# Layer norm, softmax attention and gated low-rank experts with a residual projection

A Trainium2 kernel in raw Bass, and a series of changes to it. Each change is traced through the code, then its result is given.

The kernel runs three phases in turn: `project_inputs` normalises `x` and forms queries, keys, values and gated expert activations, `attend` runs 32 attention heads, and `project_output` applies the last matrix and adds `x` and the bias. Projections and scores use a high and a low part of each operand, so a packed head takes three blocks of 32 rows in `kp[s]` and `qp[s]`. Row `PACK`, which is 96, carries ones against the negated row maximum. In `attend` the tensor engine makes scores for the maxima (`scores`), transposed scores (`scores_t`) and value products, the scalar engine takes exponentials, the vector engine reduces maxima, the gpsimd engine adds tiles for the row sums, and the sync engine reloads the three key and query slots. Within a phase, every order between engines is a hand-written semaphore count.

## The inputs

The reference program's inputs, by name, type and shape:

~~~text
L0_attn_x: float32 [1, 2048, 1024]
L0_attn_attn_qkvw: float32 [1024, 3072]
L0_attn_attn_qkvb: float32 [3072]
L0_attn_attn_ow: float32 [1024, 1024]
L0_attn_attn_ob: float32 [1024]
L0_ffn_A_w: float32 [512, 1024]
L0_ffn_B_w: float32 [1024, 512]
L0_ffn_Wq_w: float32 [16, 1024]
L0_ffn_keys: float32 [64, 16]
~~~

## The kernel

This version passes the check below. Parts that the changes do not touch are left out, as marked.

~~~python
from contextlib import ExitStack
import concourse.bass as bass
from concourse import mybir
F32 = mybir.dt.float32
F32R = mybir.dt.float32r
ALU = mybir.AluOpType
ACT = mybir.ActivationFunctionType
AX_X = mybir.AxisListType.X
P = 128
T = 2048
D = 1024
HEADS = 32
HD = D // HEADS
SCALE = HD ** -0.5
EPS = 1e-5
KT = D // P
TT = T // P
NQ = 512
QB = T // NQ
CHUNK = NQ // P
EXPERTS = 64
RANK = 8
BOTTLENECK = EXPERTS * RANK
ROUTER = 16
SCALING = 2.0
LOWEST = -3.0e38
ROUTER_BLOCK = 0
QK_BLOCKS = 2 * D // P
Z_BLOCKS = BOTTLENECK // P
Z0 = 1 + QK_BLOCKS
BLOCKS = Z0 + Z_BLOCKS
WROW = KT * P + 1
V_TILES = 8
V_GROUPS = (D // NQ) * (TT // V_TILES)
V_STEPS = V_GROUPS * KT
V_SLOTS = 4
PACK = 3 * HD
BASE_TILE = 0
CHAIN_TILES = [3, 6, 9, 12, 14]
POOL_TILES = [1, 2, 4, 5, 7, 8, 10, 11, 13, 15]
POOL_ORDER = [2, 3, 4, 5, 6, 7, 8, 9, 10, 11, 12, 13, 15, 14]
LAST_CHAIN_TILES = [3, 6, 9]
LAST_POOL_TILES = [1, 2, 4, 5, 7, 8, 10]
LAST_POOL_ORDER = [2, 3, 4, 5, 6, 7, 8, 9, 10]
LAST_ONES_TILES = [11, 12, 13, 14, 15]
LAST = HEADS - 1
SLOTS = 3
RING = 8
LEAD = 4
TRANSPOSED_AT = TT - LEAD + 1
WIDE_FROM = (HEADS - 2, TT - LEAD)
SUMS_AT, RECIPROCAL_AT = 6, 9
OUT_KT = KT + Z_BLOCKS
READY_KT = OUT_KT - 1
FIRST_KT = 4
EARLY = 6
def wait(eng, sem, value):
    if isinstance(value, int) and value <= 0:
        return
    eng.wait_ge(sem, value)
def project_inputs(nc, x, wcat, wv, vb, keys_t, qk_scr, v_scr, gate_scr, cz_scr, ehi, qk0, part_max0):
    with ExitStack() as ctx:
        def sb(name, shape, dt=F32):
            return ctx.enter_context(nc.sbuf_tensor(name, shape, dt))
        def sem(name):
            return ctx.enter_context(nc.semaphore(name))
        xhi = sb("xhi", [P, KT, T], F32R)
        xlo = sb("xlo", [P, KT, T], F32R)
        wraw = sb("wraw", [P, 2, WROW])
        whi = sb("whi", [P, 2, KT * P], F32R)
        wlo = sb("wlo", [P, 2, KT * P], F32R)
        elo = sb("elo", [P, 2, T])
        stage = sb("stage", [P, 2 * T])
        ident = sb("ident", [P, P])
        keys = sb("keys", [ROUTER, EXPERTS])
        vbias = sb("vbias", [P, D])
        stats = sb("stats", [P, CHUNK, 2, 6])
        mv = sb("mv", [P, CHUNK, 2])
# ... lines 79 to 83 left out
        ps = ctx.enter_context(nc.psum_tensor("ps_a", [P, 8, NQ], F32))
# ... lines 85 to 137 left out
        def quarter(blk, nb):
            return 4 * blk + nb + 1
        def product(blk, nb):
            return 2 * nb + blk + 1 if isinstance(blk, int) and blk < 2 else quarter(blk, nb)
        def hi_count(blk, nb):
            return 4 * blk + nb - 3
        def v_slot(w, n):
            r = n % V_SLOTS
            return w[:, 1 - r // 2, r % 2 * NQ:(r % 2 + 1) * NQ]
# ... lines 147 to 152 left out
        QK_STORED = 32 * QK_BLOCKS // 2
        V_STORED = 16 * V_GROUPS
# ... lines 155 to 158 left out
        def pair(i):
            return [(u, 2 * i + u + 1) for u in range(2)]
        qp0, kp0 = (qk0[:, u, :] for u in range(2))
        def maxima0(q):
            return [divmod(n, QB) for n in range(5 * (q - 2), min(5 * (q - 1), QB * TT))] if q >= 2 else []
        def bank0(t, b):
            return 4 + (QB * t + b) % 4
        block = ctx.enter_context(nc.Block())
        @block.sync
        def _(sp):
            def load_w(blk, slot):
                sp.dma_start(wraw[:, slot, :], wcat[bass.ds(blk, 1), :, :].rearrange("a p n -> (a p) n")) \
                    .then_inc(w_loaded[slot], 16)
            def load_gates(b, u):
                for r in range(RANK):
                    sp.dma_start(gates[r::RANK, u, :], gate_scr[16 * b:16 * b + 16, :]) \
                        .then_inc(gates_loaded[u], 16)
            def store_qk(blk, u):
                row = (blk - 1) * P
                for part, ev in ((0, ehi), (1, elo)):
                    sp.dma_start(qk_scr[part, bass.ds(row, P), :], ev[:, u, :]).then_inc(stored[u], 16)
            for t in range(CHUNK):
                sp.dma_start(x_in[:, t, :], x[t * P:(t + 1) * P, :]).then_inc(x_loaded[t], 16)
# ... lines 182 to 185 left out
            with sp.Fori(1, QB) as c:
                for t in range(CHUNK):
                    sp.wait_ge(xn_ready, CHUNK * c + t - CHUNK + 1)
                    sp.dma_start(x_in[:, t, :], x[bass.ds((CHUNK * c + t) * P, P), :]).then_inc(x_loaded[t], 16)
            sp.wait_ge(wlo_done, 1)
            load_w(2, 0)
            def after_qk(i):
# ... lines 193 to 205 left out
            def store_v(q):
# ... lines 207 to 209 left out
                sp.dma_start(v_scr[t * P:(t + CHUNK) * P, half * NQ:(half + 1) * NQ].rearrange("(j p) c -> p j c", p=P),
                             v_out[:, CHUNK * (q % 2):CHUNK * (q % 2 + 1), :]).then_inc(stored[q % 2], 16)
            for u, blk in pair(QK_BLOCKS // 2 - 1):
                sp.wait_ge(lo_done, quarter(blk, 3))
# ... lines 214 to 216 left out
            for n in range(V_SLOTS, V_STEPS):
                sp.wait_ge(vlo_done, n - V_SLOTS + 1)
                load_v(n)
                if n == V_SLOTS + 1:
# ... lines 221 to 223 left out
                if n == V_SLOTS + 3:
                    for u in range(2):
                        sp.wait_ge(stored[u], QK_STORED)
                    for row, dst in ((0, qp0), (D, kp0)):
                        for r, hl in enumerate((0, 0, 1) if row == 0 else (0, 1, 0)):
# ... lines 229 to 233 left out
            for u in range(2):
                sp.wait_ge(vlo_done, V_STEPS - 2 + 2 * u)
                load_w(Z0 + u, (u + 1) % 2)
            for q in range(2 * V_GROUPS - 4, 2 * V_GROUPS):
                store_v(q)
            for b in range(Z_BLOCKS):
                blk, u = Z0 + b, b % 2
                sp.wait_ge(lo_done, quarter(blk, 3))
                for half in range(2):
                    c = slice(half * T // 2, (half + 1) * T // 2)
                    sp.dma_start(cz_scr[b * P:(b + 1) * P, c], elo[:, u, c]).then_inc(stored[u], 16)
                if blk + 2 < BLOCKS:
                    load_w(blk + 2, (u + 1) % 2)
                    load_gates(b + 2, u)
            sp.wait_ge(neg0_ready, 1)
            sp.dma_start(qp0[PACK:PACK + 1, :].bitcast(F32), neg_max0[:, :]).then_inc(negmax0_loaded, 16)
            sp.wait_ge(negmax0_loaded, 16)
            for u in range(2):
                sp.wait_ge(stored[u], QK_STORED + V_STORED + 32 * Z_BLOCKS // 2)
        @block.gpsimd
        def _(pool):
            pool.memset(ident[:, :], 0.0).then_inc(ident_done, 1)
            pool.wait_ge(ident_done, 1)
            pool.affine_select(out=ident[:, :], in_=ident[:, :], compare_op=ALU.not_equal, fill=1.0,
                               base=0, pattern=[[-1, P]], channel_multiplier=1).then_inc(ident_done, 1)
            def split(blk, slot):
                pool.wait_ge(whi_done, blk + 1)
                pool.tensor_tensor(wlo[:, slot, :], wraw[:, slot, 0:KT * P], whi[:, slot, :].bitcast(F32),
                                   ALU.subtract).then_inc(wlo_done, 1)
            split(0, 0)
            with pool.Fori(0, QK_BLOCKS // 2) as i:
                for u, blk in pair(i):
                    split(blk, (u + 1) % 2)
            for n in range(V_STEPS):
                pool.wait_ge(vhi_done, n + 1)
                pool.tensor_tensor(v_slot(wlo, n), v_slot(wraw, n), v_slot(whi, n).bitcast(F32), ALU.subtract) \
                    .then_inc(vlo_done, 1)
            for blk in range(Z0, BLOCKS):
                split(blk, blk % 2)
            pool.wait_ge(wlo_done, BLOCKS)
            pool.wait_ge(stored[1], QK_STORED)
            pool.memset(kp0[PACK:PACK + 1, :].bitcast(F32), 1.0).then_inc(ones0_done, 1)
            pool.wait_ge(ones0_done, 1)
        @block.tensor
        def _(pe):
            pe.wait_ge(ident_done, 2)
            def transpose_x(c, half):
                for t in (2 * half, 2 * half + 1):
                    n = CHUNK * c + t
                    pe.wait_ge(xn_ready, n + 1)
                    wait(pe, xlo_done, n - 1)
                    for k in range(KT):
                        last = pe.transpose(ps[:, 4 + 2 * (t % 2) + k // 4, (k % 4) * P:(k % 4 + 1) * P],
                                            xn[:, t, k * P:(k + 1) * P], ident[:, :])
                    last.then_inc(xt_ready, 1)
            def project(slot, nb):
                n = 0
                tk = bass.ds(nb * NQ, NQ)
# ... lines 292 to 298 left out
            def qk_block(u, blk):
                pe.wait_ge(wlo_done, blk + 1)
                for nb in range(QB):
                    wait(pe, lo_done, quarter(blk - 1, nb))
                    project((u + 1) % 2, nb)
            def first_block(blk, c):
                pe.wait_ge(wlo_done, blk + 1)
                if blk == 0:
                    pe.wait_ge(xhi_done, CHUNK * (c + 1))
# ... lines 308 to 334 left out
            for n in range(V_STEPS):
                g, k = divmod(n, KT)
                pe.wait_ge(vlo_done, n + 1)
                for j in range(V_TILES):
                    if k == 0 and g >= 1:
# ... lines 340 to 343 left out
                    for i, (xx, w) in enumerate(((xhi, whi), (xlo, whi), (xhi, wlo))):
                        last = pe.matmul(ps[:, j, :], xx[:, k, t * P:(t + 1) * P], v_slot(w, n),
                                         start=(k == 0 and i == 0), stop=(k == KT - 1 and i == 2))
                    if k == KT - 1:
                        last.then_inc(v_ready, 1)
                if k < KT - 1:
                    last.then_inc(v_ready, 1)
            def maximum0(t, b):
                n = QB * t + b
                if n == 0:
                    pe.wait_ge(kq0_loaded, 16 * 6)
                    pe.wait_ge(v_taken, V_TILES * V_GROUPS)
                wait(pe, max0_free, n - 3)
                pe.matmul(ps[:, bank0(t, b), :], qp0[0:PACK, t * P:(t + 1) * P], kp0[0:PACK, b * NQ:(b + 1) * NQ],
                          start=True, stop=True).then_inc(max0_ready, 1)
            for z in range(Z_BLOCKS):
                blk = Z0 + z
                pe.wait_ge(wlo_done, blk + 1)
                for nb in range(QB):
                    if z == 0:
                        pe.wait_ge(v_taken, V_TILES * (V_GROUPS - 1) + nb + 1)
                    else:
                        pe.wait_ge(lo_done, quarter(blk - 1, nb))
                    left0 = maxima0(QB * z + nb)
# ... lines 368 to 381 left out
        def _(act):
            def round_w(blk, slot, loads):
                act.wait_ge(w_loaded[slot], 16 * loads)
                wait(act, mm_ready, product(blk - 2, 3) if not isinstance(blk, int) or blk >= 2 else 0)
                act.activation(whi[:, slot, :], wraw[:, slot, 0:KT * P], ACT.Copy).then_inc(whi_done, 1)
            def deviation(c, half):
                for t in (2 * half, 2 * half + 1):
# ... lines 389 to 406 left out
            def q_part(u, blk, nb):
                c = slice(nb * NQ, (nb + 1) * NQ)
                act.wait_ge(mm_ready, product(blk, nb))
                act.activation(ehi[:, u, c].bitcast(F32R), ps[:, nb, :], ACT.Identity,
                               bias=wraw[:, (u + 1) % 2, KT * P:WROW]).then_inc(hi_done, 1)
            def round_v(n):
                act.wait_ge(vw_loaded[n % V_SLOTS], 16 * (n // V_SLOTS + 1))
                if n < V_SLOTS:
                    act.wait_ge(mm_ready, product(Z0 - 2 + n // 2, 3))
                else:
                    act.wait_ge(v_ready, v_step(n - V_SLOTS))
                act.activation(v_slot(whi, n), v_slot(wraw, n), ACT.Copy).then_inc(vhi_done, 1)
            for u, blk in pair(0):
                for nb in range(QB):
# ... lines 421 to 426 left out
            with act.Fori(1, QK_BLOCKS // 2 - 1) as i:
                for u, blk in pair(i):
                    act.wait_ge(stored[u], 32 * i)
                    for nb in range(QB):
                        if nb == 1:
                            round_w(blk + 1, u, i + 2)
                        q_part(u, blk, nb)
            for u, blk in pair(QK_BLOCKS // 2 - 1):
                act.wait_ge(stored[u], 32 * (QK_BLOCKS // 2 - 1))
                for nb in range(QB):
                    if nb == 1 and u == 0:
# ... lines 438 to 449 left out
        def _(dve):
# ... lines 451 to 539 left out
            with dve.Fori(1, QK_BLOCKS // 2) as i:
                for u, blk in pair(i):
                    dve.wait_ge(stored[u], 32 * i)
                    rest(u, blk)
            dve.wait_ge(vbias_loaded, 16)
            for n in range(V_GROUPS * V_TILES):
                g, j = divmod(n, V_TILES)
                half = v_place(g)[0]
                dve.wait_ge(v_ready, v_tile(g, j))
                dve.wait_ge(stored[j // CHUNK], QK_STORED + 16 * g)
                dve.tensor_tensor(v_out[:, j, :], ps[:, j, :], vbias[:, half * NQ:(half + 1) * NQ], ALU.add) \
                    .then_inc(v_taken, 1)
            for b in range(Z_BLOCKS):
                blk, u = Z0 + b, b % 2
                dve.wait_ge(stored[u], QK_STORED + V_STORED + 32 * (b // 2))
                dve.wait_ge(gates_loaded[u], 16 * RANK * (b // 2 + 1))
                for nb in range(QB):
# ... lines 557 to 569 left out
def attend(nc, qk_scr, v_scr, recip_scr, cz_scr, w2, w_early, early_loaded, qk0, part_max0, craw, ready_loaded, tail):
    with ExitStack() as ctx:
        def sb(name, shape, dt=F32):
            return ctx.enter_context(nc.sbuf_tensor(name, shape, dt))
        def sem(name):
            return ctx.enter_context(nc.semaphore(name))
# ... lines 576 to 585 left out
        row_max = [sb(f"row_max{s}", [P, TT]) for s in range(2)]
        neg_max = [sb(f"neg_max{s}", [TT, P]) for s in range(2)]
        ones = sb("ones", [P, HD])
        ident = sb("ident_b", [P, P])
        ps = ctx.enter_context(nc.psum_tensor("ps_b", [P, 8, NQ], F32))
        ST_BANKS, RING_BANKS = 3, 4
        RING_BANK, PV_BANK = 3, 7
        ident_done = sem("b_ident_done")
        ones_done = sem("ones_done")
        kq_loaded = [sem(f"kq_loaded{s}") for s in range(SLOTS)]
        v_loaded = [sem(f"v_loaded{s}") for s in range(SLOTS)]
        negmax_loaded = [sem(f"negmax_loaded{s}") for s in range(SLOTS)]
        st_ready = sem("st_ready")
        exp_done = sem("exp_done")
        pv_done = sem("pv_done")
        pool_done = sem("pool_done")
        cleared = sem("cleared")
        chained = [sem("chained0"), sem("chained1")]
        mx_ready = sem("mx_ready")
        mx_free = sem("mx_free")
        rowmax_ready = sem("rowmax_ready")
# ... lines 607 to 609 left out
        sums_taken = sem("sums_taken")
        sums_spread = sem("sums_spread")
        recip_done = sem("recip_done")
        recip_stored = sem("recip_stored")
        recip_loaded = sem("recip_loaded")
        ctx_ready = sem("ctx_ready")
        ctx_stored = [sem("ctx_stored0"), sem("ctx_stored1")]
        def loads(h):
            return h // SLOTS + (1 if h % SLOTS else 0)
        def maxima_at(h, t):
            if h == 0:
                first, count = (6 * (t - 1), 6) if t < 6 else (30 + 5 * (t - 6), 5)
                return [(1 + n // 64, n // QB % TT, n % QB) for n in range(first, first + count)] if t else []
            hn, tn = (h + 1, t + LEAD) if t + LEAD < TT else (h + 2, t + LEAD - TT)
            return [(hn, tn, b) for b in range(QB)] if hn < HEADS else []
        ring_order = []
        for h in range(HEADS):
            for t in range(TT):
                ring_order += [("max", *u) for u in maxima_at(h, t)]
# ... lines 629 to 635 left out
        for u in ring_order:
            maxima_until.append(maxima_until[-1] + (u[0] == "max"))
            ready_until.append(ready_until[-1] + (u[0] != "sum"))
        def ring_bank(u):
            if u == ("sum", LAST, 0, 0):
                u = ("sum", LAST - 1, 0, 0)
            return RING_BANK + ring_place[u] % RING_BANKS
# ... lines 643 to 645 left out
        wide = [(first_wide + i) % ST_BANKS for i in range(ST_BANKS)] + unused
        def st_bank(n):
            if n < first_wide:
                return n % ST_BANKS
            return wide[(n - first_wide) % len(wide)]
# ... lines 651 to 656 left out
        def wait_ring(eng, u):
            if u == ("sum", LAST, 0, 0):
                eng.wait_ge(sums_taken, LAST)
                return
            n = ring_place[u] - RING_BANKS
            if n < 0:
                return
            kind, h = ring_order[n][:2]
            if kind == "max":
                eng.wait_ge(mx_free, maxima_until[n + 1])
            elif kind == "sum":
                eng.wait_ge(sums_taken, h + 1)
            else:
                eng.wait_ge(neg_ready, h)
        def pool_tiles(h):
            return LAST_POOL_TILES if h == LAST else POOL_TILES
# ... lines 673 to 680 left out
        def based(h, t):
            return t == BASE_TILE
        def slot(h, t):
            return ((TT - 1) * h + t - 1) % RING
        def tile(h, t):
# ... lines 686 to 695 left out
        def _(sp):
            def load_keys(h):
                s, row = h % SLOTS, h * HD + D
                for r, hl in enumerate((0, 1, 0)):
                    sp.dma_start(kp[s][r * HD:(r + 1) * HD, :].bitcast(F32), qk_scr[hl, row:row + HD, :]) \
                        .then_inc(kq_loaded[s], 16)
            def load_queries(h):
                s, row = h % SLOTS, h * HD
                for r, hl in enumerate((0, 0, 1)):
                    sp.dma_start(qp[s][r * HD:(r + 1) * HD, :].bitcast(F32), qk_scr[hl, row:row + HD, :]) \
                        .then_inc(kq_loaded[s], 16)
            def load_values(h):
                s = h % SLOTS
                sp.dma_start(vh[s][:, :, :], v_scr[:, h * HD:(h + 1) * HD].rearrange("(t p) c -> p t c", p=P)) \
                    .then_inc(v_loaded[s], 16)
            def load_negmax(h):
                s = h % SLOTS
                sp.wait_ge(neg_ready, h)
                sp.dma_start(qp[s][PACK:PACK + 1, :].bitcast(F32), neg_max[h % 2][:, :]).then_inc(negmax_loaded[s], 16)
            def invert_sums(h):
                sp.wait_ge(sums_taken, h + 1)
                for b in range(QB):
                    sp.dma_start(sums_q[b * HD:(b + 1) * HD, :], sums_b[b * HD:b * HD + 1, :]) \
                        .then_inc(sums_spread, 16)
                sp.wait_ge(recip_done, h + 1)
                sp.dma_start(recip_scr.rearrange("(p c) -> p c", p=P), recip_q[:, :]).then_inc(recip_stored, 16)
                sp.wait_ge(recip_stored, 16 * (h + 1))
                for b in range(QB):
                    sp.dma_start(recip_b[b * HD:(b + 1) * HD, :],
                                 recip_scr[b * NQ:(b + 1) * NQ].partition_broadcast(HD)).then_inc(recip_loaded, 16)
            def store_ctx(h):
                for b in range(QB):
                    sp.wait_ge(ctx_ready, h + 1)
                    sp.dma_start(cz_scr[BOTTLENECK + h * HD:BOTTLENECK + (h + 1) * HD, b * NQ:(b + 1) * NQ],
                                 out_ctx[h % 2][b * HD:(b + 1) * HD, :]).then_inc(ctx_stored[h % 2], 16)
            def load_ready_rows():
                for s in range(2):
# ... lines 733 to 746 left out
            for h in range(HEADS):
                if h >= 1:
                    sp.wait_ge(pv_done, TT * h)
                    if h + 2 < HEADS:
                        load_keys(h + 2)
                    if h >= 2:
                        store_ctx(h - 2)
                    if h == LAST:
                        load_ready_rows()
                    if h + 2 < HEADS:
                        sp.wait_ge(pv_done, TT * h + 4)
                        load_queries(h + 2)
                    invert_sums(h - 1)
                    if h + 2 < HEADS:
                        load_values(h + 2)
                if h < LAST:
                    load_negmax(h + 1)
            store_ctx(LAST - 1)
            for s in range(2):
                sp.wait_ge(ctx_stored[s], 16 * QB * (HEADS // 2 - (LAST % 2 == s)))
            sp.wait_ge(sums_taken, HEADS)
            for b in range(QB):
                sp.dma_start(sums_q[b * HD:(b + 1) * HD, :], sums_b[b * HD:b * HD + 1, :]).then_inc(last_spread, 16)
        @block.gpsimd
        def _(pool):
            pool.memset(ident[:, :], 0.0).then_inc(ident_done, 1)
            pool.wait_ge(ident_done, 1)
            pool.affine_select(out=ident[:, :], in_=ident[:, :], compare_op=ALU.not_equal, fill=1.0,
                               base=0, pattern=[[-1, P]], channel_multiplier=1).then_inc(ident_done, 1)
            pool.memset(ones[:, :], 1.0).then_inc(ones_done, 1)
            for s in range(1, SLOTS):
                pool.wait_ge(ones_done, s)
                pool.memset(kp[s][PACK:PACK + 1, :].bitcast(F32), 1.0).then_inc(ones_done, 1)
            pool.wait_ge(ones_done, SLOTS)
            def add(h, t):
                n = pool_tiles(h).index(t)
                acc = psum_p[h % 2]
                if n == 1:
                    wait(pool, sum_ready, h - 1)
                else:
                    pool.wait_ge(pool_done, pool_adds(h) + n - 1)
                pool.wait_ge(exp_done, 64 * h + 4 * t + 4)
                first = acc if n > 1 else tile(h, pool_tiles(h)[0])
                pool.tensor_tensor(acc[:, :], first[:, :], tile(h, t)[:, :], ALU.add).then_inc(pool_done, 1)
            def normalise(h):
                pool.wait_ge(raw_done, h + 1)
                pool.wait_ge(recip_loaded, 16 * QB * (h + 1))
                wait(pool, ctx_stored[h % 2], 16 * QB * (h // 2))
                pool.tensor_tensor(out_ctx[h % 2][:, :], raw_ctx[h % 3][:, :], recip_b[:, :], ALU.mult) \
                    .then_inc(ctx_ready, 1)
            def chain(h, t):
                if t == chain_tiles(h)[0]:
                    pool.wait_ge(pv_done, TT * h + BASE_TILE + 1)
                wait(pool, chained[h % 2], chain_count(h, t) - 16)
                pool.wait_ge(exp_done, 64 * h + 4 * t + 4)
                pool.sem_inc(cleared, 1)
                pool.dma_start(psum_q[h % 2][:, :], tile(h, t)[:, :], accum_op=ALU.add) \
                    .then_inc(chained[h % 2], 16)
            for h in range(HEADS):
                if h >= 2:
                    normalise(h - 2)
                for t in LAST_POOL_ORDER if h == LAST else POOL_ORDER:
                    if h == LAST and t == LAST_POOL_TILES[-1]:
                        normalise(LAST - 1)
                    if t in chain_tiles(h):
                        chain(h, t)
                    else:
                        add(h, t)
        @block.tensor
        def _(pe):
            def scores_t(h, t, b):
                n = 64 * h + 4 * t + b
                s = h % SLOTS
                if before_in_bank[n] is not None:
                    pe.wait_ge(exp_done, before_in_bank[n] + 1)
                elif n >= ST_BANKS:
                    pe.wait_ge(mx_free, all_maxima)
                pe.matmul(ps[:, st_bank(n), :], kp[s][0:PACK + 1, t * P:(t + 1) * P],
                          qp[s][0:PACK + 1, b * NQ:(b + 1) * NQ], start=True, stop=True).then_inc(st_ready, 1)
            def scores(hn, tn, b):
                s = hn % SLOTS
                u = ("max", hn, tn, b)
                wait_ring(pe, u)
                if tn == 0 and b == 0:
                    pe.wait_ge(kq_loaded[s], 16 * 6 * loads(hn))
                pe.matmul(ps[:, ring_bank(u), :], qp[s][0:PACK, tn * P:(tn + 1) * P],
                          kp[s][0:PACK, b * NQ:(b + 1) * NQ], start=True, stop=True).then_inc(mx_ready, 1)
            def transpose_max(h):
                u = ("flip", h, 0, 0)
                if h == 1:
                    pe.wait_ge(ident_done, 2)
                pe.wait_ge(rowmax_ready, h)
                wait_ring(pe, u)
                pe.transpose(ps[0:TT, ring_bank(u), 0:P], row_max[h % 2][:, :], ident[:, :]).then_inc(mx_ready, 1)
            def values(h, t):
                pe.wait_ge(exp_done, 64 * h + 4 * t + 4)
                if t == 0:
                    pe.wait_ge(v_loaded[h % SLOTS], 16 * (h // SLOTS + 1))
                    wait(pe, raw_done, h)
                for b in range(QB):
# ... lines 847 to 854 left out
            def sums(h):
# ... lines 856 to 859 left out
                pe.wait_ge(pool_done, pool_count(h, POOL_TILES[-1]))
                sum_of(ring_bank(u), psum_p[h % 2], False, True).then_inc(sum_ready, 1)
            def last_sums(t):
                u = ("sum", LAST, 0, 0)
# ... lines 864 to 886 left out
            for h in range(HEADS):
                if h >= 1:
                    pe.wait_ge(ones_done, SLOTS)
                    pe.wait_ge(negmax_loaded[h % SLOTS], 16 * loads(h))
                for t in range(TT):
                    step(h, t)
# ... lines 893 to 901 left out
            pe.wait_ge(pool_done, pool_count(LAST, LAST_POOL_TILES[-1]))
            sum_of(bank, psum_p[LAST % 2], False, True).then_inc(sum_ready, 1)
        @block.scalar
        def _(act):
            def take_raw(h):
                act.wait_ge(pv_done, TT * (h + 1))
                wait(act, ctx_ready, h - 2)
                act.activation(raw_ctx[h % 3][:, :], ps[:, PV_BANK, :], ACT.Copy).then_inc(raw_done, 1)
            def take_sums(h):
                act.wait_ge(sum_ready, h + 1)
                wait(act, sums_spread, 16 * QB * h)
                act.activation(sums_b[:, :], ps[:, ring_bank(("sum", h, 0, 0)), :], ACT.Copy).then_inc(sums_taken, 1)
            def wait_tile(h, t):
                if based(h, t):
                    wait(act, sum_ready, h - 1)
                    return
                if previous[h, t] is None:
                    return
                hp, tp = previous[h, t]
                act.wait_ge(pv_done, TT * hp + tp + 1)
                if tp in chain_tiles(hp):
                    act.wait_ge(chained[hp % 2], chain_count(hp, tp))
                elif tp in pool_tiles(hp):
                    act.wait_ge(pool_done, pool_count(hp, tp))
            for h in range(HEADS):
                for t in range(TT):
                    wait_tile(h, t)
                    for b in range(QB):
                        n = 64 * h + 4 * t + b
                        act.wait_ge(st_ready, n + 1)
                        act.activation(tile(h, t)[:, b * NQ:(b + 1) * NQ], ps[:, st_bank(n), :],
                                       ACT.Exp, scale=SCALE).then_inc(exp_done, 1)
                    if t == 0 and h >= 1:
                        take_raw(h - 1)
                    if t == SUMS_AT and h >= 1:
                        take_sums(h - 1)
            take_raw(LAST)
            take_sums(LAST)
        @block.vector
        def _(dve):
            def take_max(hn, tn, b):
                u = ("max", hn, tn, b)
                dve.wait_ge(mx_ready, ready_count(u))
                dve.tensor_reduce(part_max[hn % 2][:, tn, b:b + 1], ps[:, ring_bank(u), :], AX_X, ALU.max) \
                    .then_inc(mx_free, 1)
            def take_transposed(h):
                u = ("flip", h, 0, 0)
                if h >= 3:
                    dve.wait_ge(negmax_loaded[(h - 2) % SLOTS], 16 * loads(h - 2))
                dve.wait_ge(mx_ready, ready_count(u))
                dve.tensor_scalar(neg_max[h % 2][:, :].bitcast(F32R), ps[0:TT, ring_bank(u), 0:P], -1.0, None,
                                  ALU.mult).then_inc(neg_ready, 1)
            def reciprocal(h):
                dve.wait_ge(sums_spread, 16 * QB * (h + 1))
                wait(dve, recip_stored, 16 * h)
                dve.reciprocal(recip_q[:, :], sums_q[:, :]).then_inc(recip_done, 1)
            def row_maxima(h):
                dve.wait_ge(mx_free, 64 * h)
                dve.tensor_reduce(row_max[h % 2][:, :], part_max[h % 2][:, :, :], AX_X, ALU.max) \
                    .then_inc(rowmax_ready, 1)
            for h in range(HEADS):
                for t in range(TT):
                    for u in maxima_at(h, t):
                        take_max(*u)
                    if t == RECIPROCAL_AT and h >= 1:
                        reciprocal(h - 1)
                    if (h + 1, TT - 1, QB - 1) in maxima_at(h, t):
                        row_maxima(h + 1)
                    if t == TRANSPOSED_AT and h < LAST:
                        take_transposed(h + 1)
def project_output(nc, x, w2, bias, cz_scr, w_early, early_loaded, ehi, recip_scr, craw, ready_loaded, tail, out):
    with ExitStack() as ctx:
        def sb(name, shape, dt=F32):
            return ctx.enter_context(nc.sbuf_tensor(name, shape, dt))
        def sem(name):
            return ctx.enter_context(nc.semaphore(name))
# ... lines 978 to 985 left out
        ps = ctx.enter_context(nc.psum_tensor("ps_c", [P, 8, NQ], F32))
# ... lines 987 to 1003 left out
        PIECES = {0: [(0, FIRST_KT), (FIRST_KT, READY_KT), (READY_KT, OUT_KT)], 1: [(0, READY_KT), (READY_KT, OUT_KT)]}
# ... lines 1005 to 1014 left out
        def _(sp):
            def load(i, u):
                tok = bass.ds((2 * i + u) * P, P)
                sp.dma_start(craw[:, u, :, :], cz_scr[:, tok].rearrange("(k p) t -> p k t", p=P)) \
                    .then_inc(c_loaded[u], 16)
                sp.dma_start(xt[:, u, :], x[tok, :]).then_inc(x_loaded[u], 16)
            def load_w(k):
                sp.dma_start(w_late[:, k - EARLY, :], w2[k * P:(k + 1) * P, :]).then_inc(w_loaded[k - EARLY], 16)
            for k in range(EARLY, EARLY + 3):
                load_w(k)
            sp.wait_ge(last_recip, 1)
            sp.dma_start(recip_scr.rearrange("(p c) -> p c", p=P), recip_q[:, :]).then_inc(last_recip_stored, 16)
            load_w(EARLY + 3)
            sp.wait_ge(last_recip_stored, 16)
            for b in range(QB):
                sp.dma_start(recip_b[b * HD:(b + 1) * HD, :],
                             recip_scr[b * NQ:(b + 1) * NQ].partition_broadcast(HD)).then_inc(last_recip_loaded, 16)
            for k in range(EARLY + 4, OUT_KT):
                load_w(k)
            sp.wait_ge(last_ready, 1)
            for b in range(QB):
                sp.dma_start(cz_scr[BOTTLENECK + LAST * HD:BOTTLENECK + HEADS * HD, b * NQ:(b + 1) * NQ],
                             sums_b[b * HD:(b + 1) * HD, :]).then_inc(last_stored, 16)
            sp.wait_ge(last_stored, 16 * QB)
            for u in range(2):
                sp.dma_start(craw[:, u, READY_KT, :], cz_scr[READY_KT * P:OUT_KT * P, u * P:(u + 1) * P]) \
                    .then_inc(c_loaded[u], 16)
            sp.dma_start(ob[:, :], bias.partition_broadcast(P)).then_inc(ob_loaded, 16)
            for u in range(2):
                sp.dma_start(xt[:, u, :], x[u * P:(u + 1) * P, :]).then_inc(x_loaded[u], 16)
            with sp.Fori(0, TT // 2 - 1) as i:
                for u in range(2):
                    n = 2 * i + u + 1
                    sp.wait_ge(clo_done, n)
                    sp.wait_ge(res_ready, n)
                    load(i + 1, u)
                    sp.dma_start(out[bass.ds((2 * i + u) * P, P), :], res[:, u, :]).then_inc(out_stored[u], 16)
            for u in range(2):
                n = TT - 1 + u
                sp.wait_ge(res_ready, n)
                sp.dma_start(out[(n - 1) * P:n * P, :], res[:, u, :]).then_inc(out_stored[u], 16)
            for u in range(2):
                sp.wait_ge(out_stored[u], 16 * TT // 2)
        @block.gpsimd
        def _(pool):
            pool.wait_ge(last_recip_loaded, 16 * QB)
            pool.tensor_tensor(sums_b[:, :], raw_last[:, :], recip_b[:, :], ALU.mult).then_inc(last_ready, 1)
            pool.wait_ge(last_ready, 1)
            pool.wait_ge(ob_loaded, 16)
            with pool.Fori(0, TT // 2) as i:
                for u in range(2):
                    pool.wait_ge(x_loaded[u], 16 * (i + 1))
                    pool.tensor_tensor(xt[:, u, :], xt[:, u, :], ob[:, :], ALU.add).then_inc(xb_done, 1)
        @block.tensor
        def _(pe):
            def tile(i, u, first=False):
                if not first:
                    pe.wait_ge(chi_done, 2 * i + u + 1)
                    pe.wait_ge(clo_done, 2 * i + u + 1)
                wait(pe, res_ready, 2 * i + u - 1)
                n = 0
                for k in range(OUT_KT):
                    if first:
                        for n_piece, (k0, k1) in enumerate(PIECES[u]):
                            if k == k0:
                                pe.wait_ge(*piece_done(u, n_piece, chi_part, chi_done))
                                pe.wait_ge(*piece_done(u, n_piece, clo_part, clo_done))
                    if first and u == 0:
                        pe.wait_ge(whi_done, k + 1)
                        pe.wait_ge(wlo_done, k + 1)
                    for c, w in ((chi, whi), (chi, wlo), (clo, whi)):
                        for b in range(2):
                            last = pe.matmul(ps[:, 2 * u + b, :], c[:, u, k, :], w[:, k, b * NQ:(b + 1) * NQ],
                                             start=(n == 0), stop=(n == 3 * OUT_KT - 1))
                        n += 1
                last.then_inc(mm_ready, 1)
            tile(0, 0, True)
            tile(0, 1, True)
            with pe.Fori(1, TT // 2) as i:
                for u in range(2):
                    tile(i, u)
        @block.scalar
        def _(act):
            def split(i, u):
                act.wait_ge(c_loaded[u], 16 * (i + 1))
                wait(act, mm_ready, 2 * i + u - 1)
                act.activation(chi[:, u, :, :], craw[:, u, :, :], ACT.Copy).then_inc(chi_done, 1)
            def split_piece(u, piece):
                k0, k1 = PIECES[u][piece]
                act.wait_ge(ready_loaded[u] if k1 <= READY_KT else c_loaded[u], 16)
                act.activation(chi[:, u, k0:k1, :], craw[:, u, k0:k1, :], ACT.Copy) \
                    .then_inc(piece_done(u, piece, chi_part, chi_done)[0], 1)
            def split_w(k):
                act.wait_ge(early_loaded if k < EARLY else w_loaded[k - EARLY], 16)
                act.activation(whi[:, k, :], raw_w(k), ACT.Copy).then_inc(whi_done, 1)
            split_piece(0, 0)
            split_w(0)
            split_w(1)
            split_piece(0, 1)
            for k in range(2, OUT_KT):
                split_w(k)
            split_piece(1, 0)
            split_piece(0, 2)
            split_piece(1, 1)
            with act.Fori(1, TT // 2) as i:
                for u in range(2):
                    split(i, u)
        @block.vector
        def _(dve):
            def split(i, u):
                dve.wait_ge(chi_done, 2 * i + u + 1)
                dve.tensor_tensor(clo[:, u, :, :], craw[:, u, :, :], chi[:, u, :, :].bitcast(F32), ALU.subtract) \
                    .then_inc(clo_done, 1)
            def split_piece(u, piece):
                k0, k1 = PIECES[u][piece]
                dve.wait_ge(*piece_done(u, piece, chi_part, chi_done))
                dve.tensor_tensor(clo[:, u, k0:k1, :], craw[:, u, k0:k1, :], chi[:, u, k0:k1, :].bitcast(F32),
                                  ALU.subtract).then_inc(piece_done(u, piece, clo_part, clo_done)[0], 1)
            def split_w(k):
                dve.wait_ge(whi_done, k + 1)
                dve.tensor_tensor(wlo[:, k, :], raw_w(k), whi[:, k, :].bitcast(F32), ALU.subtract) \
                    .then_inc(wlo_done, 1)
            def finish(i, u):
                dve.wait_ge(mm_ready, 2 * i + u + 1)
                dve.wait_ge(xb_done, 2 * i + u + 1)
                wait(dve, out_stored[u], 16 * i)
                dve.tensor_tensor(res[:, u, :], ps[:, 2 * u:2 * u + 2, :].rearrange("p b n -> p (b n)"),
                                  xt[:, u, :], ALU.add).then_inc(res_ready, 1)
            split_piece(0, 0)
            split_w(0)
            dve.wait_ge(last_spread, 16 * QB)
            dve.reciprocal(recip_q[:, :], sums_q[:, :]).then_inc(last_recip, 1)
            split_w(1)
            split_piece(0, 1)
            for k in range(2, OUT_KT):
                split_w(k)
            split_piece(1, 0)
            split_piece(0, 2)
            split_piece(1, 1)
            for u in range(2):
                finish(0, u)
                split(1, u)
            with dve.Fori(1, TT // 2 - 1) as i:
                for u in range(2):
                    finish(i, u)
                    split(i + 1, u)
            for u in range(2):
                finish(TT // 2 - 1, u)
def build(nc, x, wcat, wv, vb, keys_t, w2, bias, out):
    qk_scr = nc.dram_tensor("qk_scr", [2, 2 * D, T], F32, kind="Internal").ap()
    v_scr = nc.dram_tensor("v_scr", [T, D], F32, kind="Internal").ap()
    gate_scr = nc.dram_tensor("gate_scr", [EXPERTS, T], F32, kind="Internal").ap()
    recip_scr = nc.dram_tensor("recip_scr", [T], F32, kind="Internal").ap()
    cz_scr = nc.dram_tensor("cz_scr", [D + BOTTLENECK, T], F32, kind="Internal").ap()
    with ExitStack() as ctx:
        with nc.sbuf_tensor("ehi", [P, 2, T], F32) as ehi:
            pass
        qk0 = ctx.enter_context(nc.sbuf_tensor("qk0", [P, 2, T], F32R))
        part_max0 = ctx.enter_context(nc.sbuf_tensor("part_max0", [P, TT, QB], F32))
        project_inputs(nc, x, wcat, wv, vb, keys_t, qk_scr, v_scr, gate_scr, cz_scr, ehi, qk0, part_max0)
        w_early = ctx.enter_context(nc.sbuf_tensor("w2_early", [P, EARLY, D], F32))
        early_loaded = ctx.enter_context(nc.semaphore("early_loaded"))
        craw = ctx.enter_context(nc.sbuf_tensor("craw", [P, 2, OUT_KT, P], F32))
        ready_loaded = [ctx.enter_context(nc.semaphore(f"ready_loaded{u}")) for u in range(2)]
        tail = [ctx.enter_context(nc.sbuf_tensor(n, [P, w], F32))
                for n, w in (("raw_last", NQ), ("sums_b", NQ), ("recip_b", NQ), ("sums_q", T // P), ("recip_q", T // P))]
        tail.append(ctx.enter_context(nc.semaphore("last_spread")))
        attend(nc, qk_scr, v_scr, recip_scr, cz_scr, w2, w_early, early_loaded, qk0, part_max0, craw, ready_loaded, tail)
        project_output(nc, x, w2, bias, cz_scr, w_early, early_loaded, ehi, recip_scr, craw, ready_loaded, tail, out)
def kernel(**inputs):
# ... lines 1185 to 1206 left out
    aps = [nc.dram_tensor(n, a.shape, F32, kind="ExternalInput").ap() for n, a in arrays.items()]
    out = nc.dram_tensor("out", [T, D], F32, kind="ExternalOutput").ap()
# ... lines 1209 to 1212 left out
~~~

## The check

Each version is built for the chip and then run in the instruction-level simulator with its race detector on. The run must end, and the outputs must be finite and agree with the reference within bounds. A version can fail by a data race (a PSUM bank conflict among them), a semaphore race, a deadlock, NaN or inf, wrong values, a read of memory that it has not written, or a refusal by the build. The simulator fills memory that was never written with NaN and refuses most reads of bytes that still belong to an earlier tile.

## Change 1, to the kernel above

~~~diff
--- before.py
+++ after.py
@@ -268,12 +268,16 @@
                 pool.wait_ge(vhi_done, n + 1)
                 pool.tensor_tensor(v_slot(wlo, n), v_slot(wraw, n), v_slot(whi, n).bitcast(F32), ALU.subtract) \
                     .then_inc(vlo_done, 1)
+                if n == KT:
+                    for u in range(2):
+                        pool.wait_ge(stored[u], QK_STORED)
+                    pool.wait_ge(vlo_done, n + 1)
+                    pool.memset(qk0[PACK:P, :, :].bitcast(F32), 0.0).then_inc(ones0_done, 1)
+                    pool.wait_ge(ones0_done, 1)
+                    pool.memset(kp0[PACK:PACK + 1, :].bitcast(F32), 1.0).then_inc(ones0_done, 1)
+                    pool.wait_ge(ones0_done, 2)
             for blk in range(Z0, BLOCKS):
                 split(blk, blk % 2)
-            pool.wait_ge(wlo_done, BLOCKS)
-            pool.wait_ge(stored[1], QK_STORED)
-            pool.memset(kp0[PACK:PACK + 1, :].bitcast(F32), 1.0).then_inc(ones0_done, 1)
-            pool.wait_ge(ones0_done, 1)
         @block.tensor
         def _(pe):
             pe.wait_ge(ident_done, 2)
@@ -352,9 +356,10 @@
                 n = QB * t + b
                 if n == 0:
                     pe.wait_ge(kq0_loaded, 16 * 6)
+                    pe.wait_ge(ones0_done, 2)
                     pe.wait_ge(v_taken, V_TILES * V_GROUPS)
                 wait(pe, max0_free, n - 3)
-                pe.matmul(ps[:, bank0(t, b), :], qp0[0:PACK, t * P:(t + 1) * P], kp0[0:PACK, b * NQ:(b + 1) * NQ],
+                pe.matmul(ps[:, bank0(t, b), :], qp0[:, t * P:(t + 1) * P], kp0[:, b * NQ:(b + 1) * NQ],
                           start=True, stop=True).then_inc(max0_ready, 1)
             for z in range(Z_BLOCKS):
                 blk = Z0 + z
@@ -592,6 +597,7 @@
         RING_BANK, PV_BANK = 3, 7
         ident_done = sem("b_ident_done")
         ones_done = sem("ones_done")
+        zero_done = sem("zero_done")
         kq_loaded = [sem(f"kq_loaded{s}") for s in range(SLOTS)]
         v_loaded = [sem(f"v_loaded{s}") for s in range(SLOTS)]
         negmax_loaded = [sem(f"negmax_loaded{s}") for s in range(SLOTS)]
@@ -616,6 +622,8 @@
         ctx_stored = [sem("ctx_stored0"), sem("ctx_stored1")]
         def loads(h):
             return h // SLOTS + (1 if h % SLOTS else 0)
+        def kq_count(h):
+            return 16 * (7 * loads(h) - (1 if h % SLOTS else 0))
         def maxima_at(h, t):
             if h == 0:
                 first, count = (6 * (t - 1), 6) if t < 6 else (30 + 5 * (t - 6), 5)
@@ -704,6 +712,10 @@
                 for r, hl in enumerate((0, 0, 1)):
                     sp.dma_start(qp[s][r * HD:(r + 1) * HD, :].bitcast(F32), qk_scr[hl, row:row + HD, :]) \
                         .then_inc(kq_loaded[s], 16)
+            def clear_row(h):
+                s = h % SLOTS
+                sp.dma_start(qp[s][PACK:PACK + 1, :].bitcast(F32), kp[s][PACK + 1:PACK + 2, :].bitcast(F32)) \
+                    .then_inc(kq_loaded[s], 16)
             def load_values(h):
                 s = h % SLOTS
                 sp.dma_start(vh[s][:, :, :], v_scr[:, h * HD:(h + 1) * HD].rearrange("(t p) c -> p t c", p=P)) \
@@ -756,6 +768,7 @@
                     if h + 2 < HEADS:
                         sp.wait_ge(pv_done, TT * h + 4)
                         load_queries(h + 2)
+                        clear_row(h + 2)
                     invert_sums(h - 1)
                     if h + 2 < HEADS:
                         load_values(h + 2)
@@ -821,16 +834,18 @@
                     pe.wait_ge(exp_done, before_in_bank[n] + 1)
                 elif n >= ST_BANKS:
                     pe.wait_ge(mx_free, all_maxima)
-                pe.matmul(ps[:, st_bank(n), :], kp[s][0:PACK + 1, t * P:(t + 1) * P],
-                          qp[s][0:PACK + 1, b * NQ:(b + 1) * NQ], start=True, stop=True).then_inc(st_ready, 1)
+                pe.matmul(ps[:, st_bank(n), :], kp[s][:, t * P:(t + 1) * P],
+                          qp[s][:, b * NQ:(b + 1) * NQ], start=True, stop=True).then_inc(st_ready, 1)
             def scores(hn, tn, b):
                 s = hn % SLOTS
                 u = ("max", hn, tn, b)
                 wait_ring(pe, u)
                 if tn == 0 and b == 0:
-                    pe.wait_ge(kq_loaded[s], 16 * 6 * loads(hn))
-                pe.matmul(ps[:, ring_bank(u), :], qp[s][0:PACK, tn * P:(tn + 1) * P],
-                          kp[s][0:PACK, b * NQ:(b + 1) * NQ], start=True, stop=True).then_inc(mx_ready, 1)
+                    pe.wait_ge(kq_loaded[s], kq_count(hn))
+                    if hn == 1:
+                        pe.wait_ge(ones_done, SLOTS)
+                pe.matmul(ps[:, ring_bank(u), :], qp[s][:, tn * P:(tn + 1) * P],
+                          kp[s][:, b * NQ:(b + 1) * NQ], start=True, stop=True).then_inc(mx_ready, 1)
             def transpose_max(h):
                 u = ("flip", h, 0, 0)
                 if h == 1:
@@ -959,6 +974,9 @@
                 dve.wait_ge(mx_free, 64 * h)
                 dve.tensor_reduce(row_max[h % 2][:, :], part_max[h % 2][:, :, :], AX_X, ALU.max) \
                     .then_inc(rowmax_ready, 1)
+            for s in range(1, SLOTS):
+                for rows in (kp[s], qp[s]):
+                    dve.memset(rows[PACK:P, :].bitcast(F32), 0.0).then_inc(zero_done, 1)
             for h in range(HEADS):
                 for t in range(TT):
                     for u in maxima_at(h, t):
~~~

The change widens the matmuls of `maximum0`, `scores` and `scores_t` to all partitions, adds zero memsets for the spare rows, and adds `clear_row`, counted by `kq_count`. Two things are to be checked: whether row `PACK` of `qp[s]` is zero whenever `scores` reads it, and whether the ones memset of `kp[s]` row `PACK` is ordered after the vector engine's zero memset of that row.

`kq_count` gives 96 for heads 1 and 2, six loads of 16, then 112 for head 3 and 208 for head 4, where each reload adds six loads and one `clear_row`. Reloaded heads therefore see row `PACK` of `qp[s]` cleared. For heads 1 and 2 the zero comes from the vector engine's memset, which raises only `zero_done`, while `scores(1, 0, 0)` waits for `kq_loaded[1]` and `ones_done`. Head 1's first read is therefore unordered.

The vector engine opens its stream by writing 0.0 to `kp[1][PACK:P]`, rows 96 to 127. The gpsimd engine writes 1.0 to row 96 of the same tensor after `pool.wait_ge(ones_done, s)` with `s` of 1, which its own memset of `ones` satisfies. The diff creates `zero_done` and contains no wait for it. Two engines thus write one row of `kp[1]` with no order, and if the zeros land last, head 1's scores lose their maximum.

This race is met before the one on `qp[1]`, because `scores(1, 0, 0)` needs `ones_done` at `SLOTS`, which follows both ones memsets.

Verdict: it fails with a data race.

Result: the version failed with a data race.

~~~text
RaceCondition: Single-core race (core 0)
WRITE(kp1) without proper synchronization with prior op WRITE(kp1) which is DVE instruction #368, but this WRITE is only synchronized with DVE instructions through #367.
Prior Instruction I-22575 : DVE Memset out=[dt.float32@kp1_set+196608:[[2048, 32], [1, 2048]]] mode=Const constant=0  update:S[zero_done]++1
Current Instruction I-4430 :  PL Memset wait:S[ones_done]>=1 out=[dt.float32@kp1_set+196608:[[2048, 1], [1, 2048]]] mode=Const constant=1065353216  update:S[ones_done]++1
~~~

## Change 2, to the kernel above

~~~diff
--- before.py
+++ after.py
@@ -268,12 +268,16 @@
                 pool.wait_ge(vhi_done, n + 1)
                 pool.tensor_tensor(v_slot(wlo, n), v_slot(wraw, n), v_slot(whi, n).bitcast(F32), ALU.subtract) \
                     .then_inc(vlo_done, 1)
+                if n == KT:
+                    for u in range(2):
+                        pool.wait_ge(stored[u], QK_STORED)
+                    pool.wait_ge(vlo_done, n + 1)
+                    pool.memset(qk0[PACK:P, :, :].bitcast(F32), 0.0).then_inc(ones0_done, 1)
+                    pool.wait_ge(ones0_done, 1)
+                    pool.memset(kp0[PACK:PACK + 1, :].bitcast(F32), 1.0).then_inc(ones0_done, 1)
+                    pool.wait_ge(ones0_done, 2)
             for blk in range(Z0, BLOCKS):
                 split(blk, blk % 2)
-            pool.wait_ge(wlo_done, BLOCKS)
-            pool.wait_ge(stored[1], QK_STORED)
-            pool.memset(kp0[PACK:PACK + 1, :].bitcast(F32), 1.0).then_inc(ones0_done, 1)
-            pool.wait_ge(ones0_done, 1)
         @block.tensor
         def _(pe):
             pe.wait_ge(ident_done, 2)
@@ -352,9 +356,10 @@
                 n = QB * t + b
                 if n == 0:
                     pe.wait_ge(kq0_loaded, 16 * 6)
+                    pe.wait_ge(ones0_done, 2)
                     pe.wait_ge(v_taken, V_TILES * V_GROUPS)
                 wait(pe, max0_free, n - 3)
-                pe.matmul(ps[:, bank0(t, b), :], qp0[0:PACK, t * P:(t + 1) * P], kp0[0:PACK, b * NQ:(b + 1) * NQ],
+                pe.matmul(ps[:, bank0(t, b), :], qp0[:, t * P:(t + 1) * P], kp0[:, b * NQ:(b + 1) * NQ],
                           start=True, stop=True).then_inc(max0_ready, 1)
             for z in range(Z_BLOCKS):
                 blk = Z0 + z
@@ -592,6 +597,7 @@
         RING_BANK, PV_BANK = 3, 7
         ident_done = sem("b_ident_done")
         ones_done = sem("ones_done")
+        zero_done = sem("zero_done")
         kq_loaded = [sem(f"kq_loaded{s}") for s in range(SLOTS)]
         v_loaded = [sem(f"v_loaded{s}") for s in range(SLOTS)]
         negmax_loaded = [sem(f"negmax_loaded{s}") for s in range(SLOTS)]
@@ -616,6 +622,8 @@
         ctx_stored = [sem("ctx_stored0"), sem("ctx_stored1")]
         def loads(h):
             return h // SLOTS + (1 if h % SLOTS else 0)
+        def kq_count(h):
+            return 16 * (7 * loads(h) - (1 if h % SLOTS else 0))
         def maxima_at(h, t):
             if h == 0:
                 first, count = (6 * (t - 1), 6) if t < 6 else (30 + 5 * (t - 6), 5)
@@ -704,6 +712,10 @@
                 for r, hl in enumerate((0, 0, 1)):
                     sp.dma_start(qp[s][r * HD:(r + 1) * HD, :].bitcast(F32), qk_scr[hl, row:row + HD, :]) \
                         .then_inc(kq_loaded[s], 16)
+            def clear_row(h):
+                s = h % SLOTS
+                sp.dma_start(qp[s][PACK:PACK + 1, :].bitcast(F32), kp[s][PACK + 1:PACK + 2, :].bitcast(F32)) \
+                    .then_inc(kq_loaded[s], 16)
             def load_values(h):
                 s = h % SLOTS
                 sp.dma_start(vh[s][:, :, :], v_scr[:, h * HD:(h + 1) * HD].rearrange("(t p) c -> p t c", p=P)) \
@@ -756,6 +768,7 @@
                     if h + 2 < HEADS:
                         sp.wait_ge(pv_done, TT * h + 4)
                         load_queries(h + 2)
+                        clear_row(h + 2)
                     invert_sums(h - 1)
                     if h + 2 < HEADS:
                         load_values(h + 2)
@@ -776,6 +789,7 @@
             pool.memset(ones[:, :], 1.0).then_inc(ones_done, 1)
             for s in range(1, SLOTS):
                 pool.wait_ge(ones_done, s)
+                pool.wait_ge(zero_done, 2 * s)
                 pool.memset(kp[s][PACK:PACK + 1, :].bitcast(F32), 1.0).then_inc(ones_done, 1)
             pool.wait_ge(ones_done, SLOTS)
             def add(h, t):
@@ -828,9 +842,11 @@
                 u = ("max", hn, tn, b)
                 wait_ring(pe, u)
                 if tn == 0 and b == 0:
-                    pe.wait_ge(kq_loaded[s], 16 * 6 * loads(hn))
-                pe.matmul(ps[:, ring_bank(u), :], qp[s][0:PACK, tn * P:(tn + 1) * P],
-                          kp[s][0:PACK, b * NQ:(b + 1) * NQ], start=True, stop=True).then_inc(mx_ready, 1)
+                    pe.wait_ge(kq_loaded[s], kq_count(hn))
+                    if hn == 1:
+                        pe.wait_ge(ones_done, SLOTS)
+                pe.matmul(ps[:, ring_bank(u), :], qp[s][:, tn * P:(tn + 1) * P],
+                          kp[s][:, b * NQ:(b + 1) * NQ], start=True, stop=True).then_inc(mx_ready, 1)
             def transpose_max(h):
                 u = ("flip", h, 0, 0)
                 if h == 1:
@@ -959,6 +975,9 @@
                 dve.wait_ge(mx_free, 64 * h)
                 dve.tensor_reduce(row_max[h % 2][:, :], part_max[h % 2][:, :, :], AX_X, ALU.max) \
                     .then_inc(rowmax_ready, 1)
+            for s in range(1, SLOTS):
+                for rows in (kp[s], qp[s]):
+                    dve.memset(rows[PACK:P, :].bitcast(F32), 0.0).then_inc(zero_done, 1)
             for h in range(HEADS):
                 for t in range(TT):
                     for u in maxima_at(h, t):
~~~

The change widens the matmuls of `maximum0` and `scores` to all partitions, with zero memsets, a `zero_done` wait before the ones memsets, and `clear_row`. Two things are to be checked: whether the waits on `zero_done` and `ones_done` order every memset of `kp[s]` and `qp[s]` before `scores` reads them, and whether `clear_row` writes row `PACK` only between `scores_t`'s last read and the next head's `scores`.

The vector stream opens with memsets of `kp[1]`, `qp[1]`, `kp[2]` and `qp[2]`, each adding 1 to `zero_done`. The Trainium skill's PSUM page calls this queue strict FIFO, so `zero_done` at `2 * s` means slot `s` is cleared. The gpsimd engine waits for that before each ones memset, and `ones_done` reaches 3 only after both. `scores(1, 0, 0)` waits for 3, and head 2 follows on the same queue. For slot 0, `maximum0` waits for `ones0_done` at 2, after `qk0[PACK:P, :, :]` is zeroed and the ones row set.

`clear_row(h + 2)` follows `sp.wait_ge(pv_done, TT * h + 4)`. Its slot last served `scores_t` of head `h - 1`; `values(h - 1, 15)` waited for `exp_done` at `64 * h`, and each exponential waited for its `st_ready`, so those reads are over. The source, row 97 of `kp[s]`, stays zero because loads end at row 95. `kq_count(3)` is 112 and `kq_count(4)` is 208, so `scores` waits for the clear. For a head `g`, `load_negmax(g)` overwrites it only after `neg_ready` at `g`, behind `mx_free` at `64 * g`.

Verdict: it passes the check.

Result: the version passed the check.

## Change 3, on top of change 2

~~~diff
--- before.py
+++ after.py
@@ -30,6 +30,7 @@
 Z0 = 1 + QK_BLOCKS
 BLOCKS = Z0 + Z_BLOCKS
 WROW = KT * P + 1
+WSLOT = (KT * P // HD + 1) * HD
 V_TILES = 8
 V_GROUPS = (D // NQ) * (TT // V_TILES)
 V_STEPS = V_GROUPS * KT
@@ -66,7 +67,7 @@
             return ctx.enter_context(nc.semaphore(name))
         xhi = sb("xhi", [P, KT, T], F32R)
         xlo = sb("xlo", [P, KT, T], F32R)
-        wraw = sb("wraw", [P, 2, WROW])
+        wraw = sb("wraw", [P, 2, WSLOT])
         whi = sb("whi", [P, 2, KT * P], F32R)
         wlo = sb("wlo", [P, 2, KT * P], F32R)
         elo = sb("elo", [P, 2, T])
@@ -167,7 +168,7 @@
         @block.sync
         def _(sp):
             def load_w(blk, slot):
-                sp.dma_start(wraw[:, slot, :], wcat[bass.ds(blk, 1), :, :].rearrange("a p n -> (a p) n")) \
+                sp.dma_start(wraw[:, slot, 0:WROW], wcat[bass.ds(blk, 1), :, :].rearrange("a p n -> (a p) n")) \
                     .then_inc(w_loaded[slot], 16)
             def load_gates(b, u):
                 for r in range(RANK):
@@ -598,6 +599,7 @@
         ident_done = sem("b_ident_done")
         ones_done = sem("ones_done")
         zero_done = sem("zero_done")
+        row_cleared = sem("row_cleared")
         kq_loaded = [sem(f"kq_loaded{s}") for s in range(SLOTS)]
         v_loaded = [sem(f"v_loaded{s}") for s in range(SLOTS)]
         negmax_loaded = [sem(f"negmax_loaded{s}") for s in range(SLOTS)]
@@ -835,8 +837,8 @@
                     pe.wait_ge(exp_done, before_in_bank[n] + 1)
                 elif n >= ST_BANKS:
                     pe.wait_ge(mx_free, all_maxima)
-                pe.matmul(ps[:, st_bank(n), :], kp[s][0:PACK + 1, t * P:(t + 1) * P],
-                          qp[s][0:PACK + 1, b * NQ:(b + 1) * NQ], start=True, stop=True).then_inc(st_ready, 1)
+                pe.matmul(ps[:, st_bank(n), :], kp[s][:, t * P:(t + 1) * P],
+                          qp[s][:, b * NQ:(b + 1) * NQ], start=True, stop=True).then_inc(st_ready, 1)
             def scores(hn, tn, b):
                 s = hn % SLOTS
                 u = ("max", hn, tn, b)
~~~

The change pads each slot of `wraw` to `WSLOT` columns, loads only `0:WROW`, declares a semaphore `row_cleared`, and widens the `scores_t` matmul to all partitions. Two things are to be checked: whether every reader of `wraw` stays within columns that a load has filled, and whether rows `PACK + 1` to `P` of `kp[s]` and `qp[s]` hold zeros in every slot when `scores_t` reads them.

`WSLOT` is (1024 // 32 + 1) * 32, or 1056 columns, and `WROW` is 1025, so `load_w` fills columns 0 to 1024 of a slot. `round_w` and the gpsimd `split` read `0:KT * P`, columns 0 to 1023. `q_part` takes its bias from `KT * P:WROW`, column 1024. `v_slot` selects `r % 2 * NQ:(r % 2 + 1) * NQ`, which ends at 1024. All are indices within a slot, so these readers never touch its last 31 columns.

Rows 96 to 127 of `kp[s]` and `qp[s]` in slots 1 and 2 are zeroed by the vector engine. In slot 0 the gpsimd engine zeroes `qk0[PACK:P, :, :]` once both `stored[u]` reach `QK_STORED`, 256. `load_keys` and `load_queries` write rows 0 to 95; the ones memset, `load_negmax` and `clear_row` write row 96 only. Rows 97 to 127 thus stay zero through every reload.

The tensor engine passes `ones_done` at `SLOTS`, which follows `zero_done` at 4, before head 1, and `ones0_done` at 2 in `maximum0`. The 31 extra products are zero, and row 96 still supplies the negated maximum.

Verdict: it passes the check.

Result: the version passed the check.

## Change 4, on top of change 3

~~~diff
--- before.py
+++ after.py
@@ -599,7 +599,6 @@
         ident_done = sem("b_ident_done")
         ones_done = sem("ones_done")
         zero_done = sem("zero_done")
-        row_cleared = sem("row_cleared")
         kq_loaded = [sem(f"kq_loaded{s}") for s in range(SLOTS)]
         v_loaded = [sem(f"v_loaded{s}") for s in range(SLOTS)]
         negmax_loaded = [sem(f"negmax_loaded{s}") for s in range(SLOTS)]
@@ -770,7 +769,6 @@
                     if h + 2 < HEADS:
                         sp.wait_ge(pv_done, TT * h + 4)
                         load_queries(h + 2)
-                        clear_row(h + 2)
                     invert_sums(h - 1)
                     if h + 2 < HEADS:
                         load_values(h + 2)
@@ -791,7 +789,6 @@
             pool.memset(ones[:, :], 1.0).then_inc(ones_done, 1)
             for s in range(1, SLOTS):
                 pool.wait_ge(ones_done, s)
-                pool.wait_ge(zero_done, 2 * s)
                 pool.memset(kp[s][PACK:PACK + 1, :].bitcast(F32), 1.0).then_inc(ones_done, 1)
             pool.wait_ge(ones_done, SLOTS)
             def add(h, t):
~~~

The change removes the semaphore `row_cleared`, the call to `clear_row` after `load_queries`, and the gpsimd engine's wait on `zero_done`. Two things are to be checked: whether the ones memset of `kp[s]` row `PACK` is ordered after the vector engine's zero memset of it, and whether the remaining loads raise `kq_loaded[s]` to `kq_count(hn)` for every head.

The vector engine's first memset in `attend` writes 0.0 to `kp[1][PACK:P]`, rows 96 to 127, and adds 1 to `zero_done`. The gpsimd engine writes 1.0 to row 96 of the same tensor, and its one remaining wait is `pool.wait_ge(ones_done, s)` with `s` of 1, met by its own memset of `ones`. The Trainium skill's architecture page says that engines run in parallel and synchronise only through semaphores. Nothing here links the two writes of `kp[1]`, so either can land last. If the zeros do, the negated maximum drops out of head 1's scores. This is a data race.

Each reload now adds six loads of 16, which is 96, while `kq_count` still counts seven. `kq_count(1)` and `kq_count(2)` are 96 and fit. `kq_count(3)` is 112 against 96, so the tensor engine would also block at `scores(3, 0, 0)`. `maxima_at(1, 12)` is where that unit first appears. The race is met long before, since even `scores(1, 0, 0)` waits for `ones_done` at `SLOTS`, behind both ones memsets.

Verdict: it fails with a data race.

Result: the version failed with a data race.

~~~text
RaceCondition: Single-core race (core 0)
WRITE(kp1) without proper synchronization with prior op WRITE(kp1) which is DVE instruction #368, but this WRITE is only synchronized with DVE instructions through #367.
Prior Instruction I-22546 : DVE Memset out=[dt.float32@kp1_set+196608:[[2048, 32], [1, 2048]]] mode=Const constant=0  update:S[zero_done]++1
Current Instruction I-4401 :  PL Memset wait:S[ones_done]>=1 out=[dt.float32@kp1_set+196608:[[2048, 1], [1, 2048]]] mode=Const constant=1065353216  update:S[ones_done]++1
~~~
